# A change to a kernel

A Trainium2 kernel in Tile for eight cores. Each change is traced through the code before it is run; then its result is given, and at the end why.

## The inputs

From the reference program:

~~~python
kernel_name = 'mk_conv_attn_hybrid_d2_conv_nhwc768_r4_7e7bc7'
~~~

The reference program's inputs, by name, type and shape, before any split over the cores:

~~~text
x: bfloat16 [8, 32, 32, 192]
L0_conv_qkv_w: bfloat16 [192, 576]
L0_conv_qkv_b: bfloat16 [576]
L0_conv_proj_w: bfloat16 [192, 192]
L0_conv_proj_b: bfloat16 [192]
L0_conv_rel_pos_h: bfloat16 [63, 16]
L0_conv_rel_pos_w: bfloat16 [63, 16]
L1_attn_Wq: bfloat16 [192, 192]
L1_attn_bq: bfloat16 [192]
L1_attn_Wk: bfloat16 [192, 192]
L1_attn_bk: bfloat16 [192]
L1_attn_Wv: bfloat16 [192, 192]
L1_attn_bv: bfloat16 [192]
L1_ffn_W1: bfloat16 [16, 192, 192]
L1_ffn_b1: bfloat16 [16, 192]
L1_ffn_W2: bfloat16 [16, 192, 192]
L1_ffn_b2: bfloat16 [16, 192]
L1_ffn_Wg: bfloat16 [16, 192]
L1_ffn_bg: bfloat16 [16]
~~~

## The kernel

This version passes the check below. Parts that the changes do not touch are left out, as marked.

~~~python
import ml_dtypes
import numpy as np
from contextlib import ExitStack
import concourse.bass as bass
from concourse import mybir
from concourse.kernels.custom_comms.mesh import tile_mesh_allgather_device
BF = mybir.dt.bfloat16
F32 = mybir.dt.float32
U32 = mybir.dt.uint32
ACTF = mybir.ActivationFunctionType
OP = mybir.AluOpType
def input_shard_spec():
    return {"x": (("core_a", "core_b", "hbm"), None, None, None)}
def consts_np():
    c = {}
    c["ident"] = np.eye(128)
    oha = np.zeros((128, 8, 128))
    for kt in range(8):
        for q in range(128):
            m = (q % 4) * 4 + kt % 4
            for j in range(4):
                oha[32 * j + 16 + m, kt, q] = 1.0
# ... lines 23 to 52 left out
GROUP = [list(range(8))]
R_LO, R_HI = 1e-30, 1e25
def kernel(tc, ins, outs):
    nc = tc.nc
    V, S, G, T, SY = nc.vector, nc.scalar, nc.gpsimd, nc.tensor, nc.sync
# ... lines 58 to 60 left out
    with ExitStack() as es:
# ... lines 62 to 67 left out
        dp = es.enter_context(tc.tile_pool(name="dp", bufs=1, space=bass.MemoryType.DRAM))
        def sb(name, shape, dt=BF, tag=None):
            return big.tile(shape, dt, name=name, tag=tag or name)
        ph = {"on": True, "n": 0}
        def mtile(shape, dt, name):
            ph["n"] += 1
            if ph["on"] and ph["n"] % 3 == 0:
                return scp.tile(shape, dt, tag="m3", name=name)
            return mp.tile(shape, dt, tag="m", name=name)
        def m32(name="m"):
            return mtile([128, 512], F32, name)
        def m16(name="mb"):
            return mtile([128, 1024], BF, name)
        ses = es.enter_context(ExitStack())
        scp = ses.enter_context(tc.psum_pool(name="scp", bufs=1))
        mses = es.enter_context(ExitStack())
        mses.enter_context(tc.manual_schedule(engines={mybir.EngineType.PE}))
        xsb = sb("xsb", [128, 8, 192])
        xv = x[0].rearrange("h w c -> (h w) c").rearrange("(p t) c -> p t c", p=128)
        def const(name, shape):
            arr = cnp[name].astype(ml_dtypes.bfloat16)
            d = nc.inline_tensor(arr, name="c_" + name)
            t = cp.tile(shape, BF, name="k_" + name)
            return d, t
# ... lines 92 to 112 left out
        gmA = cp.tile([128, 192], F32, name="gmA")
        gmB = cp.tile([64, 192], F32, name="gmB")
# ... lines 115 to 121 left out
        eps5 = cp.tile([128, 1], F32, name="eps5")
        V.memset(eps5[:], 1e-5)
        wtmp = cp.tile([128, 1], F32, name="wtmp")
        S.preload_act_table_set("natural_log_exp_and_others")
        S.activation(wtmp[:], eps5[:], ACTF.Exp)
        ZZ = sb("ZZ", [128, 12288], tag="Z")
        ZA = ZZ[:, 0:8192].rearrange("p (a b c d e) -> p a b c d e", a=8, b=4, c=2, d=4)
        ZB = ZZ[:, 8192:12288].rearrange("p (a b c) -> p a b c", a=32, b=4)
        V.memset(ZZ[:, 8192:12288].bitcast(U32), 0)
        V.memset(ZZ[:, 0:4096].bitcast(U32), 0)
        def pad_alloc(name):
            pa = sb(name + "pA", [128, 3, 4, 32])
            pb = sb(name + "pB", [65, 3, 4, 32])
            G.memset(pa[:].rearrange("p g j c -> p (g j c)").bitcast(U32), 0)
            G.memset(pb[:].rearrange("p g j c -> p (g j c)").bitcast(U32), 0)
            return pa, pb
        def pad_fill(p, a, b, off):
            G.tensor_copy(p[0][:, :, :, 0:16], a[:, off:off + 192].rearrange("p (g j c) -> p g j c", g=3, j=4))
            G.tensor_copy(p[1][:, :, :, 0:16], b[:, off:off + 192].rearrange("p (g j c) -> p g j c", g=3, j=4))
# ... lines 141 to 143 left out
        mhalf = cp.tile([128, 8], F32, name="mhalf")
# ... lines 145 to 152 left out
        KV = sb("KV", [128, 6144], tag="X1")
# ... lines 154 to 161 left out
        ones1 = cp.tile([1, 128], BF, name="ones1")
        G.memset(ones1[:], 1.0)
        px = scp.tile([128, 1024], F32, tag="sc3", name="px")
# ... lines 165 to 170 left out
        def fill_rel():
            zc = sb("zc", [128, 2048], tag="X2")
            mh = scp.tile([128, 1024], F32, tag="sc2", name="mh")
# ... lines 174 to 191 left out
        stA = wk.tile([128, 2, 6], F32, tag="gst", name="gstA")
        stB = wk.tile([128, 2, 6], F32, tag="gst", name="gstB")
        gs = wk.tile([128, 4], F32, tag="gs", name="gs")
        for h in range(2):
            V.bn_stats(stA[:, h, :], xTA[:, h * 512:h * 512 + 512])
        mvA = wk.tile([128, 2], F32, tag="gmv", name="mvA")
# ... lines 198 to 200 left out
        mvB = wk.tile([128, 2], F32, tag="gmv", name="mvB")
# ... lines 202 to 206 left out
        gps = up.tile([128, 512], F32, tag="u", name="gps")
# ... lines 208 to 211 left out
        def norm_coef(n, ps, nm):
            g = wk.tile([128, 2], F32, tag="ngg", name="ngg" + nm)
            V.tensor_copy(g[0:n, :], ps)
            var = wk.tile([128, 1], F32, tag="ngv", name="ngv" + nm)
            V.scalar_tensor_tensor(var[0:n, :], g[0:n, 0:1], g[0:n, 0:1], g[0:n, 1:2], OP.mult, OP.subtract)
            lv = wk.tile([128, 1], F32, tag="ngl", name="ngl" + nm)
            S.activation(lv[0:n, :], var[0:n, :], ACTF.Ln, scale=-1.0, bias=eps5[0:n, :])
            rs = wk.tile([128, 1], F32, tag="ngr", name="ngr" + nm)
            S.activation(rs[0:n, :], lv[0:n, :], ACTF.Exp, scale=-0.5)
            nb = wk.tile([128, 1], F32, tag="ngb", name="ngb" + nm)
            V.scalar_tensor_tensor(nb[0:n, :], g[0:n, 0:1], -1.0, rs[0:n, :], OP.mult, OP.mult)
            return rs, nb
        wm = scp.tile([128, 1024], F32, tag="sc2", name="wm")
        def keep_warm(n, dst=None):
            d = wm if dst is None else dst
            for i in range(n):
                T.matmul(d[:, 0:512], lhsT=ident[:], rhs=w1A[:, 0:512], start=True, stop=True)
# ... lines 229 to 235 left out
        def q_alloc(nm):
            return [[[sb("%s%d%d%d" % (nm, v, a, b), [128, 3, 512], tag="Q%d%d" % (a, b + 2 * v)) for b in range(2)] for a in range(2)]
                    for v in range(2)]
        Qa = q_alloc("Qa")
        def proj_T(dst_ps, w, g, sA_, sB_, blk):
            c = slice(blk * 512, blk * 512 + 512)
            T.matmul(dst_ps, lhsT=w[0][:, g].rearrange("p j c -> p (j c)"), rhs=sA_[:, c], start=True, stop=False)
            T.matmul(dst_ps, lhsT=w[1][:, g].rearrange("p j c -> p (j c)"), rhs=sB_[:, c], start=False, stop=True)
        def k1(g, blk):
            c = slice(blk * 512, blk * 512 + 512)
            for v in range(2):
                ps = m32("k1ps")
                proj_T(ps[:], wk_[v], g, xnA, xnB, blk)
                V.tensor_tensor(Ka[v][:, g, c], ps[:], oh[v][:, c], OP.add)
        def q1_parts(g, blk, first=False):
# ... lines 251 to 253 left out
            def p0():
                ps = m32("q1ps")
                proj_T(ps[:], wq, g, xnA, xnB, blk)
                st["q"] = wk.tile([128, 512], BF, tag="qT", name="qT")
                ev(st["q"][:], ps[:])
# ... lines 259 to 275 left out
            def pb():
                qT = st["q"]
                rb = m32("rb")
                for qh in range(32):
                    rq = qT[:].rearrange("p (t q) -> p t q", t=4)[:, :, 4 * qh:4 * qh + 4]
                    ro = rb[:].rearrange("p (t q) -> p t q", t=4)[:, :, 4 * qh:4 * qh + 4]
                    T.matmul(ro, lhsT=ZB[:, qh].rearrange("p j m -> p (j m)"), rhs=rq, start=True, stop=True)
                st["w"] = wk.tile([128, 512], BF, tag="RW", name="RW")
                ev(st["w"][:], rb[:])
            return [p0, pb, lambda: pa(0), lambda: pa(1)]
        def vproj(dst, sA_, sB_, wvA, wvB, t0):
            ps = m32("vps")
            for u in range(2):
                c = slice((t0 + u) * 128, (t0 + u) * 128 + 128)
                o = ps[:, u * 192:u * 192 + 192]
                T.matmul(o, lhsT=sA_[:, c], rhs=wvA, start=True, stop=False)
                T.matmul(o, lhsT=sB_[:, c], rhs=wvB, start=False, stop=True)
            V.tensor_copy(dst[:, t0:t0 + 2, :, 0:16], ps[:, 0:384].rearrange("p (t h c) -> p t h c", t=2, h=12))
# ... lines 294 to 297 left out
        class Stream:
            def __init__(self):
                self.kind = {}
                self.cur = None
                self.pool = scp
                self.seq = [("sc2", 2, False), ("sc3", 2, True)]
                self.dense = False
                self.warm = (1, 0)
                self.hist = []
                self.ready = []
            def start(self, seq):
                self.flush()
                self.seq = seq
                self.warm = (2, 0)
            def bank(self, u):
                tag, w, _ = self.seq[0]
                if self.cur is None:
                    self.cur = self.pool.tile([128, w * 512], F32, tag=tag, name="sct")
                    self.pt = pp.tile([128, w * 512], BF, tag="P2", name="P")
                    self.units = []
                b = len(self.units)
                self.units.append((u, self.cur[:, b * 512:b * 512 + 512], self.pt[:, b * 512:b * 512 + 512]))
                if len(self.units) == w:
                    self.flush()
            def flush(self):
                if self.cur is None:
                    return
                w = len(self.units) * 512
                scores, scale, _ = self.kind[self.units[0][0][2]]
                if not self.seq[0][2]:
                    keep_warm(self.warm[1 if self.dense else 0], self.cur)
                scores(self.units)
                S.activation(self.pt[:, 0:w], self.cur[:, 0:w], ACTF.Exp, scale=scale)
                self.hist.append(self.units)
                self.cur = None
                end = self.seq[0][2]
                self.seq = self.seq[1:] + self.seq[:1]
                if end:
                    bgd.per += 1
                    u, bgd.urgent = bgd.urgent, []
                    self.emit_av(2)
                    for f in u:
                        f()
                    if bgd.two:
                        bgd.light(2)
                        bgd.dr += 1
                        self.dense = bgd.heavy(1 + bgd.dr % 2) > 0
                    else:
                        n = bgd.begin()
                        bgd.run(n)
                        self.dense = n > 0 and bgd.per % 2 == 0
            def emit_av(self, keep):
                while len(self.hist) > keep:
                    self.ready += self.hist.pop(0)
                while len(self.ready) >= 4 or (keep == 0 and self.ready):
                    k = self.ready[0][0][2]
                    b = [u for u in self.ready[:4] if u[0][2] == k]
                    self.kind[k][2](b)
                    self.ready = self.ready[len(b):]
            def drain(self):
                self.flush()
                self.emit_av(0)
                bgd.run_urgent()
        class Background:
            def __init__(self):
# ... lines 363 to 365 left out
                self.urgent = []
                self.two = False
                self.per = 0
                self.at = {}
                self.L, self.D = [], []
                self.dr = 0
                self.tail = False
                self.alt = False
                self.cur = None
            def ready(self, g):
                k, lag = g
                if k == "slot":
                    return len(free) > lag
                return k in self.at and self.per >= self.at[k] + lag
            def light(self, limit):
                n = 0
                for ch in self.L:
                    if n >= limit:
                        break
                    while ch and isinstance(ch[0], tuple) and self.ready(ch[0]):
                        ch.pop(0)
                    if ch and not isinstance(ch[0], tuple):
                        ch.pop(0)()
                        n += 1
                self.L = [c for c in self.L if c]
            def heavy(self, limit):
                n = 0
                while n < limit:
                    if self.cur is None:
                        c = [ch for ch in self.D if self.ready(ch[0])]
                        if not c:
                            return n
                        self.cur = c[0]
# ... lines 399 to 401 left out
                    n += 1
                    if not self.cur:
                        self.cur = None
                return n
            def run_urgent(self):
                u, self.urgent = self.urgent, []
                for f in u:
                    f()
            def add(self, fns, n):
                self.q += list(fns)
                self.rate = len(self.q) / float(max(n, 1))
            def begin(self):
                if not self.q:
                    self.credit = 0.0
                    return 0
                self.credit = min(self.credit + self.rate, 8.0)
                n = min(int(self.credit), 3)
                self.credit -= n
                return n
            def run(self, n):
                while self.q and n > 0:
                    if isinstance(self.q[0], tuple):
                        if self.q[0] not in done:
                            return
                        self.q.pop(0)
                        continue
                    self.q.pop(0)()
                    n -= 1
            def flush(self):
                self.run_urgent()
                while self.q:
                    f = self.q.pop(0)
                    if not isinstance(f, tuple):
                        f()
        free = [("X1", 0), ("X1", 1), ("X2", 0), ("X2", 1)]
        bgd = Background()
        rcall = sb("rcall", [128, 192], F32)
        def norm_o(g, n, U, O, rc, key):
            nt = n // 128
            ub = wk.tile([128, 512], BF, tag="ub", name="ub", bufs=6)
            V.tensor_copy(ub[:, 0:n], U[:, 0:n])
            def rest():
                tp = m16("utp")
                for tl in range(nt):
                    T.transpose(tp[:, tl * 128:(tl + 1) * 128], ub[:, tl * 128:(tl + 1) * 128], ident[:])
                tv = tp[:, 0:n].rearrange("p (t j c) -> p t j c", t=nt, j=4)
                r4 = rc.rearrange("p (t j o) -> p t j o", t=nt, j=4)
                V.reciprocal(r4, tv[:, :, :, 16:17])
                V.tensor_tensor(O[:, 0:nt, g * 64:(g + 1) * 64].rearrange("p t (j c) -> p t j c", j=4),
                                tv[:, :, :, 0:16], r4.to_broadcast([128, nt, 4, 16]), OP.mult)
                done.add(key)
                bgd.at[key] = bgd.per
            bgd.urgent.append(rest)
        FIRST = [(0, 0), (0, 1), (0, 2), (1, 0)]
        def make_av(kind, Va, blocks, Os, rc0):
            U = {}
            st = {"k": 0}
            def av(units):
                for i in range(max(len(u[0][1]) for u in units)):
                    for (u, _, p) in units:
                        j, segs, _k = u
                        if i >= len(segs):
                            continue
                        blk, g, kt = segs[i]
                        off, n = blocks[blk]
                        key = (blk, g)
                        shared = kind == 2 and key in FIRST
                        if key not in U:
                            if kind == 2:
                                if "t" not in st:
                                    st["t"] = up.tile([128, 512], F32, tag="u", name="U2")
                                h = st["k"] % 4
                                st["k"] += 1
                                U[key] = [st["t"][:, h * 128:h * 128 + 128], 0]
                            else:
                                U[key] = [up.tile([128, 512], F32, tag="u", name="U"), 0]
                        ent = U[key]
                        T.matmul(ent[0][32 * j:32 * j + 32, 0:n], lhsT=Va[:, kt, 4 * g + j, :], rhs=p[:, i * n:(i + 1) * n],
                                 start=(kt == 0 and (not shared or key == FIRST[0])), stop=(kt == 7 and (not shared or key == FIRST[-1])))
                        ent[1] += 1
                        if ent[1] == 32 and (not shared or key == FIRST[-1]):
                            for k2 in (FIRST if shared else [key]):
                                b2, gg = k2
                                c = rc0 + (blocks[b2][0] // 128) * 12 + gg * 4 * (n // 128)
                                norm_o(gg, n, U[k2][0], Os[b2], rcall[:, c:c + 4 * (n // 128)], (kind, b2, gg))
                                del U[k2]
            return av
        t1 = sb("t1", [128, 8, 192], F32)
        def layernorm(t, tts, dst):
            n = len(tts)
            mv = wk.tile([128, 4, 2], F32, tag="lmv", name="lmv")
            for i, tt in enumerate(tts):
                st = wk.tile([128, 6], F32, tag="lst", name="lst")
                V.bn_stats(st[:], t[:, tt, :])
                V.bn_aggr(mv[:, i, :], st[:])
            ve = wk.tile([128, 4], F32, tag="lve", name="lve")
            V.tensor_scalar(ve[:, 0:n], mv[:, 0:n, 1], 1e-5, None, OP.add)
            rs = wk.tile([128, 4], F32, tag="lrs", name="lrs")
            G.tensor_tensor(rs[:, 0:n], ve[:, 0:n], mhalf[:, 0:n], OP.pow)
            nb = wk.tile([128, 4], F32, tag="lnb", name="lnb")
            V.scalar_tensor_tensor(nb[:, 0:n], mv[:, 0:n, 0], -1.0, rs[:, 0:n], OP.mult, OP.mult)
            for i, tt in enumerate(tts):
                V.tensor_scalar(dst(i), t[:, tt, :], rs[:, i:i + 1], nb[:, i:i + 1], OP.mult, OP.add)
        def to_T(src, dA, dB, co, nt):
            tp = m16("ttp")
            n = nt * 128
            for tl in range(nt):
                T.transpose(tp[:, tl * 128:(tl + 1) * 128], src(tl)[:, 0:128], ident[:])
            for tl in range(nt):
                T.transpose(tp[0:64, 512 + tl * 128:512 + (tl + 1) * 128], src(tl)[:, 128:192], ident[:])
            c = slice(co, co + n)
            V.tensor_copy(dA[:, c], tp[:, 0:n])
            V.tensor_copy(dB[0:64, c], tp[0:64, 512:512 + n])
        W = {}
        tn = {}
        def post1_parts(blk, O):
            st = {}
            off, n = blocks1[blk]
            nt = n // 128
            t0 = off // 128
            def proj(tp):
                ps = m32("pjp")
                for u in range(2):
                    tl = tp * 2 + u
                    c = slice(tl * 128, tl * 128 + 128)
                    o = ps[:, u * 192:u * 192 + 192]
                    T.matmul(o, lhsT=oTA[:, c], rhs=W["pw"][0][:], start=True, stop=False)
                    T.matmul(o, lhsT=oTB[:, c], rhs=W["pw"][1][:], start=False, stop=True)
                tt = t0 + tp * 2
                V.tensor_tensor(t1[:, tt:tt + 2, :].rearrange("p a b -> p (a b)"), ps[:, 0:384],
                                xsb[:, tt:tt + 2, :].rearrange("p a b -> p (a b)"), OP.add)
            def ln():
                st["tn"] = wk.tile([128, 4, 192], BF, tag="tn", name="tn")
                layernorm(t1, [t0 + i for i in range(nt)], lambda i: st["tn"][:, i, :])
            def fin():
                if blk == 0:
                    tn["A"] = sb("tnA", [128, 1024], tag="xnA")
                    tn["B"] = sb("tnB", [65, 1024], tag="xnB")
                    G.memset(tn["B"][64:65, :], 1.0)
                to_T(lambda tl: st["tn"][:, tl, :], tn["A"], tn["B"], off, nt)
            return ([lambda: to_T(lambda tl: O[:, tl, :], oTA, oTB, 0, nt), lambda: None] + [lambda tp=tp: proj(tp) for tp in range(nt // 2)]
                    + [ln, lambda: None, lambda: None, fin, lambda: None])
        Q2, K2 = {}, {}
        def qk2_parts(blk):
            off, n = blocks1[blk]
            half = off // 512
            def one(g, which):
                if half not in Q2:
                    Q2[half] = sb("Q2_%d" % half, [128, 3, 512], tag="Q0%d" % (half * 2))
                    K2[half] = sb("K2_%d" % half, [128, 3, 512], tag="Q1%d" % (half * 2))
                w, d = (W["k2"], K2) if which == "k" else (W["q2"], Q2)
                ps = m32("qk2")
                c = slice(off, off + n)
                T.matmul(ps[:, 0:n], lhsT=w[0][:, g].rearrange("p j c -> p (j c)"), rhs=tn["A"][:, c], start=True, stop=False)
                T.matmul(ps[:, 0:n], lhsT=w[1][:, g].rearrange("p j c -> p (j c)"), rhs=tn["B"][:, c], start=False, stop=True)
                V.tensor_copy(d[half][:, g, off % 512:off % 512 + n], ps[:, 0:n])
            r = []
            for g in range(3):
                r.append(lambda g=g: one(g, "k"))
                r.append(lambda g=g: one(g, "q"))
                if g == 0:
                    for tp in range(n // 256):
                        r.append(lambda tp=tp: vproj(Va2, tn["A"], tn["B"], W["v2"][0][:], W["v2"][1][:], off // 128 + tp * 2))
            return r
        blocks1 = {0: (0, 512), 1: (512, 256), 2: (768, 256)}
        def scores1(units):
            for i in range(max(len(u[0][1]) for u in units)):
                for (u, o, _) in units:
                    j, segs, _k = u
                    if i >= len(segs):
                        continue
                    blk, g, kt = segs[i]
                    off, n = blocks1[blk]
                    r = slice(64 * (j // 2), 64 * (j // 2) + 64)
                    T.matmul(o[:, i * n:(i + 1) * n], lhsT=Ka[j % 2][r, g, kt * 128:kt * 128 + 128],
                             rhs=Qa[j % 2][kt // 4][off // 512][r, g, off % 512:off % 512 + n], start=True, stop=True)
        O1 = {b: sb("O1_%d" % b, [128, n // 128, 192]) for b, (_, n) in blocks1.items()}
        sm = Stream()
        sm.kind[1] = (scores1, 1.0, make_av(1, Va1, blocks1, O1, 0))
        k1(0, 0)
        keep_warm(3)
        for f in q1_parts(0, 0, True):
            f()
            keep_warm(3)
        def wload(name, wap, bap):
            a = sb(name + "A", [128, 192])
            b = sb(name + "B", [65, 192])
            SY.dma_start(out=a[:], in_=wap[0:128, :])
            SY.dma_start(out=b[0:64, :], in_=wap[128:192, :])
            SY.dma_start(out=b[64:65, :], in_=bap[:].unsqueeze(0))
            return a, b
        def load_w(n):
            if n[-1] == "1":
                ab = sb(n + "s", [128, 24, 192], tag="X2")
            else:
                ab = sb(n + "s", [128, 12288], tag="Z")[:, 0:4608].rearrange("p (a b) -> p a b", a=24)
            a, b = ab[:, 0:16, :], ab[:, 16:24, :]
            SY.dma_start(out=a, in_=ins[n][:, 0:128, :].rearrange("e h d -> h e d"))
            for hf in range(2):
                SY.dma_start(out=b[64 * hf:64 * hf + 64, :, :], in_=ins[n][8 * hf:8 * hf + 8, 128:192, :].rearrange("e h d -> h e d"))
            return a, b
        def loads2():
            W["pw"] = wload("pw", ins["L0_conv_proj_w"], ins["L0_conv_proj_b"])
            W["q2s"] = wload("q2", ins["L1_attn_Wq"], ins["L1_attn_bq"])
            W["k2s"] = wload("k2", ins["L1_attn_Wk"], ins["L1_attn_bk"])
            W["v2"] = wload("v2", ins["L1_attn_Wv"], ins["L1_attn_bv"])
            W["wg"] = sb("wgs", [16, 192])
            SY.dma_start(out=W["wg"][:], in_=ins["L1_ffn_Wg"][:, :])
            W["1s"] = load_w("L1_ffn_W1")
            for n in ("b1", "b2"):
                W[n] = sb(n + "s", [16, 192])
# ... lines 613 to 615 left out
            io_d = nc.inline_tensor(np.tile(np.arange(16, dtype=np.float32), (128, 1)), name="c_iota")
            W["iota"] = cp.tile([128, 16], F32, name="iota16")
            SY.dma_start(out=W["iota"][:], in_=io_d[:])
            W["q2"] = pad_alloc("wq2")
            W["k2"] = pad_alloc("wk2")
            pad_fill(W["q2"], W["q2s"][0], W["q2s"][1], 0)
            pad_fill(W["k2"], W["k2s"][0], W["k2s"][1], 0)
        loads2()
        xnd = [dp.tile([128, 1024], BF, name="xndA"), dp.tile([64, 1024], BF, name="xndB")]
# ... lines 625 to 627 left out
        W2p = sb("W2p", [128, 24, 192])
        def wt_parts(key, name, dst):
            def get():
                return W[key]
            def pA(i0):
                ps = m16("wtp")
                fa = get()[0].rearrange("p e d -> p (e d)")
                for u in range(4):
                    T.transpose(ps[:, u * 128:u * 128 + 128], fa[:, (i0 + u) * 128:(i0 + u + 1) * 128], ident[:])
                V.tensor_copy(dst[:, i0:i0 + 4, 0:128], ps[:, 0:512].rearrange("p (a b) -> p a b", a=4))
            def pB(i0):
                ps = m16("wtp")
                fb = get()[1].rearrange("p e d -> p (e d)")
                for u in range(4):
                    T.transpose(ps[:, u * 128:u * 128 + 128], fb[:, (i0 + u) * 128:(i0 + u + 1) * 128], ident[:])
                V.tensor_copy(dst[:].rearrange("p (hf i) c -> p i hf c", hf=2)[:, i0:i0 + 4, :, 128:192],
                              ps[:, 0:512].rearrange("p (i hf c) -> p i hf c", i=4, hf=2))
            return [lambda i0=i0: pA(i0) for i0 in range(0, 24, 4)] + [lambda i0=i0: pB(i0) for i0 in range(0, 12, 4)]
        wgA = sb("wgA", [128, 16])
        wgB = sb("wgB", [128, 16])
        def wg_trans():
            ps = m16("wgp")
            T.transpose(ps[:, 0:16], W["wg"][:, 0:128], ident[0:16, 0:16])
            T.transpose(ps[:, 16:32], W["wg"][:, 64:192], ident[0:16, 0:16])
            V.tensor_copy(wgA[:], ps[:, 0:16])
            V.tensor_copy(wgB[:], ps[:, 16:32])
        wvA, wvB = w1A[:, 384:576], w1B[:, 384:576]
        vp = [lambda t0=t0: vproj(Va1, xnA, xnB, wvA, wvB, t0) for t0 in (0, 2, 4, 6)]
        wt1 = wt_parts("1s", "L1_ffn_W1", W1p)
        wt2 = wt_parts("2s", "L1_ffn_W2", W2p)
        nop = lambda: None
        qa, qb = q1_parts(1, 0), q1_parts(2, 0)
        qc, qd, qe = q1_parts(0, 1), q1_parts(1, 1), q1_parts(2, 1)
        prep = {
            (0, 0): [vp[0], lambda: k1(0, 1), vp[1], qa[0], vp[2], qa[1], vp[3], qa[2], lambda: k1(1, 0), qa[3], lambda: k1(1, 1)],
            (0, 1): [qb[0], lambda: k1(2, 0), qb[1], qb[2], lambda: k1(2, 1), qb[3]],
            (0, 2): [qc[0], qd[0], qc[1], qc[2], qd[1], qc[3], qd[2], qd[3]],
        }
        late = [qe[0], nop] + qe[1:] + [(1, 0, 2)] + post1_parts(0, O1[0]) + qk2_parts(0) + [lambda: W.__setitem__("2s", load_w("L1_ffn_W2"))] + [(1, 1, 2)] + post1_parts(1, O1[1]) + qk2_parts(1)
        for blk in range(3):
            n = blocks1[blk][1]
            m = 512 // n
            if blk == 1:
                bgd.add(late, 22)
            for g in range(3):
                if blk == 0:
                    bgd.add(prep[(blk, g)], 7)
                for k0 in range(0, 8, m):
                    for j in (0, 2, 1, 3):
                        sm.bank((j, [(blk, g, kt) for kt in range(k0, k0 + m)], 1))
        blocks2 = {b: (128 * b, 128) for b in range(8)}
        def scores2(units):
            for i in range(max(len(u[0][1]) for u in units)):
                for (u, o, _) in units:
                    j, segs, _k = u
                    if i >= len(segs):
                        continue
                    blk, g, kt = segs[i]
                    off, n = blocks2[blk]
                    r = slice(32 * j, 32 * j + 32)
                    k4 = (kt % 4) * 128
                    T.matmul(o[:, i * n:(i + 1) * n], lhsT=K2[kt // 4][r, g, k4:k4 + 128],
                             rhs=Q2[off // 512][r, g, off % 512:off % 512 + n], start=True, stop=True)
        O2 = {b: sb("O2_%d" % b, [128, n // 128, 192]) for b, (_, n) in blocks2.items()}
        sm.kind[2] = (scores2, float(1.0 / np.sqrt(192.0)), make_av(2, Va2, blocks2, O2, 96))
        sm.flush()
        sm.flush()
        ses.close()
        ph["on"] = False
        ses = es.enter_context(ExitStack())
        scp = ses.enter_context(tc.psum_pool(name="scp2", bufs=1))
        sm.pool = scp
        moe_t = scp.tile([128, 512], F32, tag="moe", name="moe_t")
        sm.start([("sA", 2, False), ("sB", 2, True)])
        moe_ps = moe_t
        rh = sb("rh", [128, 16, 192], tag="KO")
        res, hpre = rh[:, 0:8, :], rh[:, 8:16, :]
        every = sb("every", [128, 8, 1536], tag="Z")
        hx = sb("hx", [128, 8, 256], tag="hx")
        W["sel"] = sb("sel", [16, 16, 128], tag="sel")
        sel_d = nc.inline_tensor(cnp["sel"].astype(ml_dtypes.bfloat16), name="c_sel")
        SY.dma_start(out=W["sel"][:].rearrange("a b c -> a (b c)"), in_=sel_d[:])
        xslot = {}
        mout = []
        gdone = set()
        def ffn(tt, last=False):
            st = {}
            def trans3(src):
                tp = m16("t3")
                for s, c0 in enumerate((0, 128, 64)):
                    T.transpose(tp[:, s * 128:(s + 1) * 128], src[:, c0:c0 + 128], ident[:])
                Sx = wk.tile([128, 3, 128], BF, tag="Sx", name="Sx", bufs=4)
                V.tensor_copy(Sx[:].rearrange("p a b -> p (a b)"), tp[:, 0:384])
                return Sx
            def mask_mult(tg):
                Sx, M = st["S"], st["M"]
                for x in ("X1", "X2"):
                    if x not in xslot:
                        xslot[x] = sb("mT" + x, [128, 2, 8, 3, 128], tag=x)
                st["slot"] = free.pop(0)
                mT = xslot[st["slot"][0]][:, st["slot"][1]]
                Mv = M[:].rearrange("p (m two) t -> p m two t", two=2)
                def mul(r, s, par):
                    k = r.stop - r.start
                    V.tensor_tensor(mT[r, :, s, :], Sx[r, s, :].unsqueeze(1).to_broadcast([k, 8, 128]), Mv[r, :, par, :], OP.mult)
                mul(slice(0, 128), 0, 0)
                mul(slice(0, 64), 1, 0)
                mul(slice(64, 128), 1, 1)
                mul(slice(0, 128), 2, 1)
                st["mT"] = mT
                if tt in mout:
                    mout.remove(tt)
            def moe(k0, k1_, Wp, bs):
                mT = st["mT"]
                if k0 == 0:
                    st["ps"] = moe_ps
                    if bgd.tail:
                        bgd.alt = not bgd.alt
                        if bgd.alt:
                            st["ps"] = up.tile([128, 512], F32, tag="u", name="moe_u")
                o = st["ps"][:, 0:192]
                for k in range(k0, k1_):
                    T.matmul(o, lhsT=mT[:, k // 3, k % 3, :], rhs=Wp[:, k, :], start=(k == 0), stop=False)
                if k1_ == 24:
                    free.append(st["slot"])
                    T.matmul(o, lhsT=st["maskT"][:], rhs=bs[:], start=False, stop=True)
            def load_M():
                M = wk.tile([128, 16, 128], BF, tag="M", name="M", bufs=3)
                d = st["md"]
                ts = d.tensor if hasattr(d, "tensor") else d
                SY.dma_start(out=M[:], in_=bass.AP(ts, d.offset, [[0, 128], [128, 16], [1, 128]]))
                st["M"] = M
                mout.append(tt)
                assert len(mout) <= 3
            def a0d():
                V.tensor_tensor(t1[:, tt, :], t1[:, tt, :], O2[tt][:, 0, :], OP.add)
                tx = wk.tile([128, 256], BF, tag="tnx", name="tnx")
                layernorm(t1, [tt], lambda i: tx[:, 0:192])
                V.tensor_copy(tx[:, 192:256], tx[:, 0:64])
                st["tx"] = tx
            def a0p():
                st["S"] = trans3(st["tx"])
            def a1a():
                Sx = st["S"]
                lp = m32("lg")
                o = lp[:, 0:16]
                T.matmul(o, lhsT=Sx[:, 0, :], rhs=wgA[:], start=True, stop=False)
                T.matmul(o, lhsT=Sx[64:128, 2, :], rhs=wgB[64:128, :], start=False, stop=False)
                T.matmul(o, lhsT=ones1[:], rhs=W["bg"][:], start=False, stop=True)
                lg = wk.tile([128, 16], F32, tag="lgs", name="lgs")
                V.tensor_copy(lg[:], o)
                mk = wk.tile([128, 16], BF, tag="mk", name="mk")
                mx = wk.tile([128, 8], F32, tag="mx", name="mx")
                ix = wk.tile([128, 8], U32, tag="ix", name="ix")
                V.max_with_indices(mx[:], ix[:], lg[:])
                xf = wk.tile([128, 1], F32, tag="xf", name="xf")
                V.tensor_copy(xf[:], ix[:, 0:1])
                V.tensor_scalar(mk[:], W["iota"][:], xf[:], None, OP.is_equal)
                st["mk"] = mk
            def a1b():
                mtp = m16("mtp")
                T.transpose(mtp[0:16, 0:128], st["mk"][:], ident[:])
                maskT = wk.tile([16, 128], BF, tag="maskT%d" % tt, name="maskT", bufs=1)
                V.tensor_copy(maskT[:], mtp[0:16, 0:128])
                st["maskT"] = maskT
                if last:
                    M = wk.tile([128, 16, 128], BF, tag="M", name="M", bufs=3)
                    for h in range(2):
                        mb = scp.tile([128, 1024], F32, tag=("sA", "sB")[h], name="mb")
                        for e in range(8):
                            T.matmul(mb[:, e * 128:(e + 1) * 128], lhsT=W["sel"][:, h * 8 + e, :], rhs=maskT[:], start=True, stop=True)
                        S.copy(M[:, h * 8:h * 8 + 8, :].rearrange("p e t -> p (e t)"), mb[:])
                    st["M"] = M
                else:
                    d = dp.tile([16, 128], BF, tag="md%d" % tt, name="md%d" % tt)
                    SY.dma_start(out=d[:], in_=maskT[:])
                    st["md"] = d[:]
                    load_M()
            def m1(k0):
                moe(k0, k0 + 6, W1p, W["b1"])
                if k0 == 18:
                    bgd.at[("h", tt)] = bgd.per
                    if last or bgd.tail:
                        gdone.add(tt)
                        bgd.at[("g", tt)] = bgd.per
                        S.activation(hx[:, tt, 0:192], st["ps"][:, 0:192], ACTF.Gelu)
                        S.activation(hx[:, tt, 192:256], st["ps"][:, 0:64], ACTF.Gelu)
                        st["dup"] = True
                    else:
                        V.tensor_copy(hpre[:, tt, :], st["ps"][:, 0:192])
            def b0():
                if "dup" not in st:
                    (V if bgd.tail else G).tensor_copy(hx[:, tt, 192:256], hx[:, tt, 0:64])
                st["S"] = trans3(hx[:, tt, :])
            def dense(f):
                f.dense = True
                return f
            def m2(k0):
                moe(k0, k0 + 6, W2p, W["b2"])
                if k0 == 18:
                    bgd.at[("r", tt)] = bgd.per
                    V.tensor_tensor(res[:, tt, :], st["ps"][:, 0:192], t1[:, tt, :], OP.add)
            return {"a0d": a0d, "a0p": a0p, "a1a": a1a, "a1b": a1b, "ld": (load_M if not last else nop),
                    "x1": lambda: mask_mult("X1"), "m1": [dense(lambda k0=k0: m1(k0)) for k0 in (0, 6, 12, 18)],
                    "b0": b0, "x2": lambda: mask_mult("X2"), "m2": [dense(lambda k0=k0: m2(k0)) for k0 in (0, 6, 12, 18)]}
        def gelu(t0, t1_):
            S.activation(hx[:, t0:t1_, 0:192], hpre[:, t0:t1_, :], ACTF.Gelu)
        ov = out[:, :, :, :].rearrange("r h w c -> r (h w c)").rearrange("r (p f) -> p r f", p=128)
        def gather(t0, t1_):
            c = slice(t0 * 192, t1_ * 192)
            tile_mesh_allgather_device(tc, every[:, :, c], res[:, t0:t1_, :].rearrange("p t c -> p (t c)"), "R p f -> S p R f",
                                       replica_groups=GROUP)
            SY.dma_start(out=ov[:, :, c], in_=every[:, :, c])
        def merge(*ls):
            r = []
            n = max(len(l) for l in ls)
            for i in range(n):
                for l in ls:
                    if i < len(l):
                        r.append(l[i])
            return r
        def banks(segs):
            for k0 in range(0, len(segs), 4):
                for j in range(4):
                    sm.bank((j, segs[k0:k0 + 4], 2))
        def pairs(first, k0, k1_):
            return [(b, g, kt) for (b, g) in first for kt in range(k0, k1_)]
        F = {t: ffn(t, t == 7) for t in range(8)}
        def mark(f, key):
            def g():
                f()
                bgd.at[key] = bgd.per
            return g
        bgd.add([(1, 2, 2)] + post1_parts(2, O1[2]) + qk2_parts(2), 6)
        banks(pairs(FIRST[:2], 0, 4) + pairs(FIRST[:2], 4, 6))
        banks(pairs(FIRST[2:], 0, 4) + pairs(FIRST[2:], 4, 6))
        bgd.flush()
        bgd.two = True
        sm.warm = (2, 0)
        keep_warm(8, m32("kw"))
        for k in ("go", ("h", -1), ("h", -2), ("r", -1), ("r", -2)):
            bgd.at[k] = bgd.per
        bgd.L.append([wg_trans])
        bgd.D.append([("go", 0)] + wt1)
        bgd.D.append([("go", 0)] + wt2)
        def gelus(c, n):
            for t in range(c, c + n):
                if t in gdone:
                    return
            gelu(c, c + n)
            if not bgd.tail:
                keep_warm(10, m32("kw"))
            for t in range(c, c + n):
                gdone.add(t)
                bgd.at[("g", t)] = bgd.per
        def chain_a(t):
            f = F[t]
            return [((2, t, 2), 0), mark(f["a0d"], ("a0", t)), (("a0", t), 2 if t < 7 else 1), f["a0p"], f["a1a"], mark(f["a1b"], ("m", t)),
                    (("m", t), 3 if t < 7 else 1), ("slot", 0), mark(f["x1"], ("x1", t))]
        def chain_c(t):
            f = F[t]
            return [(("h", t), 0), f["ld"], (("g", t), 2 if t < 4 else 1), f["b0"], ("slot", 0), mark(f["x2"], ("x2", t))]
        def chain_d(t):
            f = F[t]
            d = Chain([(("x1", t), 2)] + f["m1"]), Chain([(("x2", t), 2)] + f["m2"])
            d[0].rank, d[1].rank = (0, t), (1, t)
            return d
        banks(pairs(FIRST, 6, 8))
        for b in range(1, 8):
            t = b - 1
            bgd.L = [chain_a(t)] + bgd.L
            if t in (1, 3):
                bgd.L.append([(("h", t), 1), lambda t=t: gelus(t - 1, 2)])
            bgd.L.append(chain_c(t))
            d1, d2 = chain_d(t)
            bgd.D.append(d1)
            bgd.D.append(d2)
            for g in range(1 if b == 1 else 0, 3):
                banks(pairs([(b, g)], 0, 8))
        sm.drain()
        def flag_sum():
            V.tensor_reduce(bsum[:], badall[:].rearrange("p r f -> p (r f)"), mybir.AxisListType.X, OP.add)
            V.tensor_copy(bsumb[:], bsum[:])
            ps = m32("fl")
            T.matmul(ps[0:1, 0:1], lhsT=bsumb[:], rhs=onesc[:], start=True, stop=True)
            V.tensor_copy(flag[:], ps[0:1, 0:1])
        bgd.tail = True
        F[7]["a0d"]()
        bgd.at[("a0", 7)] = bgd.per
        ok = wk.tile([128, 192], F32, tag="ok", name="ok", bufs=1)
        gsum = wk.tile([128, 1], F32, tag="gsum", name="gsum", bufs=1)
        bad = wk.tile([128, 16], BF, tag="bad", name="bad", bufs=1)
        V.tensor_scalar(ok[:], rcall[:], R_LO, None, OP.is_gt)
        V.scalar_tensor_tensor(ok[:], rcall[:], R_HI, ok[:], OP.is_lt, OP.mult, accum_out=gsum[:])
        V.tensor_scalar(bad[:], gsum[:].to_broadcast([128, 16]), 192.0, None, OP.not_equal)
        badall = wk.tile([128, 8, 16], BF, tag="badall", name="badall", bufs=1)
        tile_mesh_allgather_device(tc, badall[:], bad[:], "R p f -> S p R f", replica_groups=GROUP)
        bsum = wk.tile([128, 1], F32, tag="bsum", name="bsum", bufs=1)
        bsumb = wk.tile([128, 1], BF, tag="bsumb", name="bsumb", bufs=1)
        flag = wk.tile([1, 1], mybir.dt.int32, tag="flag", name="flag", bufs=1)
        onesc = cp.tile([128, 1], BF, name="onesc")
        V.memset(onesc[:], 1.0)
        bgd.L = [chain_a(7)[2:]] + bgd.L
        for t in range(4, 7):
            bgd.L.append([(("h", t), 0), lambda t=t: gelus(t, 1)])
        bgd.L.append(chain_c(7)[2:])
        d1, d2 = chain_d(7)
        bgd.D = sorted(bgd.D + [d1, d2], key=lambda c: c.rank)
        gs_ = [(0, 4), (4, 6)]
        n = 0
        while bgd.L or bgd.D or bgd.cur:
            bgd.per += 1
            n += 1
            assert n < 200
            bgd.light(3)
            bgd.heavy(2 if ("m", 7) in bgd.at and ("x1", 7) not in bgd.at else 1)
            if gs_ and all(("r", t) in bgd.at for t in range(*gs_[0])):
                gather(*gs_.pop(0))
        for g in gs_:
            gather(*g)
        flag_sum()
        gather(6, 8)
        ses.close()
        mses.close()
        fr = nc.values_load(flag[0:1, 0:1])
        with tc.If(fr > 0), ExitStack() as fes:
            scp = fes.enter_context(tc.psum_pool(name="scp3", bufs=1))
            xnA = sb("xnA3", [128, 1024], tag="xnA")
            xnB = sb("xnB3", [65, 1024], tag="xnB")
# ... lines 957 to 963 left out
            ZZ = sb("ZZ3", [128, 12288], tag="Z")
            ZA = ZZ[:, 0:8192].rearrange("p (a b c d e) -> p a b c d e", a=8, b=4, c=2, d=4)
            ZB = ZZ[:, 8192:12288].rearrange("p (a b c) -> p a b c", a=32, b=4)
            V.memset(ZZ[:].bitcast(U32), 0)
            KV = sb("KV3", [128, 6144], tag="X1")
# ... lines 969 to 980 left out
            def exact(head, tt, score, scale, Va, dst):
                ps = scp.tile([128, 1024], F32, tag="sc2", name="xs")
                for a in range(2):
                    score(ps[:, a * 512:a * 512 + 512], head // 4, slice(32 * (head % 4), 32 * (head % 4) + 32), tt, a)
                mx = wk.tile([128, 1], F32, tag="xmx", name="xmx")
                V.tensor_reduce(mx[:], ps[:], mybir.AxisListType.X, OP.max)
                nm = wk.tile([128, 1], F32, tag="xnm", name="xnm")
                V.tensor_scalar(nm[:], mx[:], -scale, None, OP.mult)
                P = pp.tile([128, 1024], BF, tag="P2", name="xP")
                S.activation(P[:], ps[:], ACTF.Exp, scale=scale, bias=nm[:])
                tp = m16("xtp")
                for kt in range(8):
                    T.transpose(tp[:, kt * 128:kt * 128 + 128], P[:, kt * 128:kt * 128 + 128], ident[:])
                PT = pp.tile([128, 1024], BF, tag="P2", name="xPT")
                V.tensor_copy(PT[:], tp[:])
                o = up.tile([128, 512], F32, tag="u", name="xo")
                for kt in range(8):
                    T.matmul(o[:, 0:32], lhsT=PT[:, kt * 128:kt * 128 + 128], rhs=Va[:, kt, head, :], start=(kt == 0), stop=(kt == 7))
                rc = wk.tile([128, 1], F32, tag="xrc", name="xrc")
                V.reciprocal(rc[:], o[:, 16:17])
                V.tensor_scalar(dst, o[:, 0:16], rc[:], None, OP.mult)
            def xs1(o, g, r, tt, a):
                c = (tt % 4) * 128
                j = r.start // 32
                rr = slice(64 * (j // 2), 64 * (j // 2) + 64)
                T.matmul(o, lhsT=Qa[j % 2][a][tt // 4][rr, g, c:c + 128], rhs=Ka[j % 2][rr, g, a * 512:a * 512 + 512], start=True, stop=True)
            def xs2(o, g, r, tt, a):
                c = (tt % 4) * 128
                T.matmul(o, lhsT=Q2[tt // 4][r, g, c:c + 128], rhs=K2[a][r, g, :], start=True, stop=True)
            for tt in range(8):
                blk = 0 if tt < 4 else 1 + (tt - 4) // 2
                for h in range(12):
                    exact(h, tt, xs1, 1.0, Va1, O1[blk][:, tt - blocks1[blk][0] // 128, h * 16:h * 16 + 16])
            Q2.clear()
            K2.clear()
            for blk in range(3):
                for f in post1_parts(blk, O1[blk]) + qk2_parts(blk):
                    f()
            for tt in range(8):
                for h in range(12):
                    exact(h, tt, xs2, float(1.0 / np.sqrt(192.0)), Va2, O2[tt][:, 0, h * 16:h * 16 + 16])
            moe_ps = scp.tile([128, 512], F32, tag="moe", name="moe3")
            rh = sb("rh3", [128, 16, 192], tag="KO")
            res, hpre = rh[:, 0:8, :], rh[:, 8:16, :]
            every = sb("every3", [128, 8, 1536], tag="Z")
            hx = sb("hx3", [128, 8, 256], tag="hx")
            xslot.clear()
            bgd.tail = False
            for tt in range(8):
                f = ffn(tt)
                for k in ("a0d", "a0p", "a1a", "a1b", "x1"):
                    f[k]()
                for m in f["m1"]:
# ... lines 1034 to 1041 left out
~~~

## The check

Each version is built for the chip and then run in the instruction-level simulator with its race detector on. The run must end, and the outputs must be finite and agree with the reference within bounds. A version can fail by a data race, a semaphore race, a deadlock, NaN or inf, wrong values, a read of memory that it has not written, or a refusal by the build. The simulator fills memory that was never written with NaN and refuses most reads of bytes that still belong to an earlier tile. Tile gives a tile its slot at its first write; tiles of one tag take their slots in the order in which the code first writes them, while other ready work may be reordered; a deadlock over slots is found when the kernel is built.

## Change 1, to the kernel above

~~~diff
--- before.py
+++ after.py
@@ -452,7 +452,7 @@
                 done.add(key)
                 bgd.at[key] = bgd.per
             bgd.urgent.append(rest)
-        FIRST = [(0, 0), (0, 1), (0, 2), (1, 0)]
+        FIRST = [[(0, 0), (0, 1), (0, 2), (1, 0)], [(1, 1), (1, 2), (2, 0), (2, 1)]]
         def make_av(kind, Va, blocks, Os, rc0):
             U = {}
             st = {"k": 0}
@@ -465,9 +465,15 @@
                         blk, g, kt = segs[i]
                         off, n = blocks[blk]
                         key = (blk, g)
-                        shared = kind == 2 and key in FIRST
+                        sh = [l for l in FIRST if key in l] if kind == 2 else []
+                        sh = sh[0] if sh else None
                         if key not in U:
-                            if kind == 2:
+                            if sh is FIRST[1]:
+                                if "t2" not in st:
+                                    st["t2"] = scp.tile([128, 512], F32, tag="m3", name="U3")
+                                h = sh.index(key)
+                                U[key] = [st["t2"][:, h * 128:h * 128 + 128], 0]
+                            elif kind == 2:
                                 if "t" not in st:
                                     st["t"] = up.tile([128, 512], F32, tag="u", name="U2")
                                 h = st["k"] % 4
@@ -477,10 +483,12 @@
                                 U[key] = [up.tile([128, 512], F32, tag="u", name="U"), 0]
                         ent = U[key]
                         T.matmul(ent[0][32 * j:32 * j + 32, 0:n], lhsT=Va[:, kt, 4 * g + j, :], rhs=p[:, i * n:(i + 1) * n],
-                                 start=(kt == 0 and (not shared or key == FIRST[0])), stop=(kt == 7 and (not shared or key == FIRST[-1])))
+                                 start=(kt == 0 and (not sh or key == sh[0])), stop=(kt == 7 and (not sh or key == sh[-1])))
                         ent[1] += 1
-                        if ent[1] == 32 and (not shared or key == FIRST[-1]):
-                            for k2 in (FIRST if shared else [key]):
+                        if ent[1] == 32 and (not sh or key == sh[-1]):
+                            if sh is FIRST[1]:
+                                bgd.at["U3"] = bgd.per
+                            for k2 in (sh or [key]):
                                 b2, gg = k2
                                 c = rc0 + (blocks[b2][0] // 128) * 12 + gg * 4 * (n // 128)
                                 norm_o(gg, n, U[k2][0], Os[b2], rcall[:, c:c + 4 * (n // 128)], (kind, b2, gg))
@@ -663,7 +671,7 @@
             (0, 1): [qb[0], lambda: k1(2, 0), qb[1], qb[2], lambda: k1(2, 1), qb[3]],
             (0, 2): [qc[0], qd[0], qc[1], qc[2], qd[1], qc[3], qd[2], qd[3]],
         }
-        late = [qe[0], nop] + qe[1:] + [(1, 0, 2)] + post1_parts(0, O1[0]) + qk2_parts(0) + [lambda: W.__setitem__("2s", load_w("L1_ffn_W2"))] + [(1, 1, 2)] + post1_parts(1, O1[1]) + qk2_parts(1)
+        late = [qe[0], nop] + qe[1:] + [(1, 0, 2)] + post1_parts(0, O1[0]) + qk2_parts(0) + [lambda: W.__setitem__("2s", load_w("L1_ffn_W2"))] + [(1, 1, 2)] + post1_parts(1, O1[1]) + qk2_parts(1) + [wg_trans] + wt1
         for blk in range(3):
             n = blocks1[blk][1]
             m = 512 // n
@@ -692,14 +700,8 @@
         sm.kind[2] = (scores2, float(1.0 / np.sqrt(192.0)), make_av(2, Va2, blocks2, O2, 96))
         sm.flush()
         sm.flush()
-        ses.close()
         ph["on"] = False
-        ses = es.enter_context(ExitStack())
-        scp = ses.enter_context(tc.psum_pool(name="scp2", bufs=1))
-        sm.pool = scp
-        moe_t = scp.tile([128, 512], F32, tag="moe", name="moe_t")
-        sm.start([("sA", 2, False), ("sB", 2, True)])
-        moe_ps = moe_t
+        sm.start([("sc2", 2, False), ("sc3", 2, True)])
         rh = sb("rh", [128, 16, 192], tag="KO")
         res, hpre = rh[:, 0:8, :], rh[:, 8:16, :]
         every = sb("every", [128, 8, 1536], tag="Z")
@@ -709,6 +711,11 @@
         SY.dma_start(out=W["sel"][:].rearrange("a b c -> a (b c)"), in_=sel_d[:])
         xslot = {}
         mout = []
+        mbank = {}
+        def get_moe():
+            if "t" not in mbank:
+                mbank["t"] = scp.tile([128, 512], F32, tag="m3", name="moe_t")
+            return mbank["t"]
         gdone = set()
         def ffn(tt, last=False):
             st = {}
@@ -740,7 +747,7 @@
             def moe(k0, k1_, Wp, bs):
                 mT = st["mT"]
                 if k0 == 0:
-                    st["ps"] = moe_ps
+                    st["ps"] = get_moe()
                     if bgd.tail:
                         bgd.alt = not bgd.alt
                         if bgd.alt:
@@ -793,7 +800,7 @@
                 if last:
                     M = wk.tile([128, 16, 128], BF, tag="M", name="M", bufs=3)
                     for h in range(2):
-                        mb = scp.tile([128, 1024], F32, tag=("sA", "sB")[h], name="mb")
+                        mb = scp.tile([128, 1024], F32, tag=("sc2", "sc3")[h], name="mb")
                         for e in range(8):
                             T.matmul(mb[:, e * 128:(e + 1) * 128], lhsT=W["sel"][:, h * 8 + e, :], rhs=maskT[:], start=True, stop=True)
                         S.copy(M[:, h * 8:h * 8 + 8, :].rearrange("p e t -> p (e t)"), mb[:])
@@ -858,18 +865,14 @@
                 f()
                 bgd.at[key] = bgd.per
             return g
-        bgd.add([(1, 2, 2)] + post1_parts(2, O1[2]) + qk2_parts(2), 6)
-        banks(pairs(FIRST[:2], 0, 4) + pairs(FIRST[:2], 4, 6))
-        banks(pairs(FIRST[2:], 0, 4) + pairs(FIRST[2:], 4, 6))
+        bgd.add(merge([(1, 2, 2)] + post1_parts(2, O1[2]) + qk2_parts(2), [nop, nop, nop, nop] + wt2), 11)
+        for l in FIRST:
+            banks(pairs(l, 0, 6))
         bgd.flush()
         bgd.two = True
         sm.warm = (2, 0)
-        keep_warm(8, m32("kw"))
         for k in ("go", ("h", -1), ("h", -2), ("r", -1), ("r", -2)):
             bgd.at[k] = bgd.per
-        bgd.L.append([wg_trans])
-        bgd.D.append([("go", 0)] + wt1)
-        bgd.D.append([("go", 0)] + wt2)
         def gelus(c, n):
             for t in range(c, c + n):
                 if t in gdone:
@@ -883,7 +886,7 @@
         def chain_a(t):
             f = F[t]
             return [((2, t, 2), 0), mark(f["a0d"], ("a0", t)), (("a0", t), 2 if t < 7 else 1), f["a0p"], f["a1a"], mark(f["a1b"], ("m", t)),
-                    (("m", t), 3 if t < 7 else 1), ("slot", 0), mark(f["x1"], ("x1", t))]
+                    (("m", t), 3 if t < 7 else 1), ("slot", 0), ("U3", 0), mark(f["x1"], ("x1", t))]
         def chain_c(t):
             f = F[t]
             return [(("h", t), 0), f["ld"], (("g", t), 2 if t < 4 else 1), f["b0"], ("slot", 0), mark(f["x2"], ("x2", t))]
@@ -892,18 +895,20 @@
             d = Chain([(("x1", t), 2)] + f["m1"]), Chain([(("x2", t), 2)] + f["m2"])
             d[0].rank, d[1].rank = (0, t), (1, t)
             return d
-        banks(pairs(FIRST, 6, 8))
+        for l in FIRST:
+            banks(pairs(l, 6, 8))
         for b in range(1, 8):
             t = b - 1
             bgd.L = [chain_a(t)] + bgd.L
             if t in (1, 3):
-                bgd.L.append([(("h", t), 1), lambda t=t: gelus(t - 1, 2)])
+                bgd.L.append([(("h", t - 1), 1), (("h", t), 1), lambda t=t: gelus(t - 1, 2)])
             bgd.L.append(chain_c(t))
             d1, d2 = chain_d(t)
             bgd.D.append(d1)
             bgd.D.append(d2)
-            for g in range(1 if b == 1 else 0, 3):
-                banks(pairs([(b, g)], 0, 8))
+            for g in range(3):
+                if (b, g) not in FIRST[0] + FIRST[1]:
+                    banks(pairs([(b, g)], 0, 8))
         sm.drain()
         def flag_sum():
             V.tensor_reduce(bsum[:], badall[:].rearrange("p r f -> p (r f)"), mybir.AxisListType.X, OP.add)
@@ -1019,7 +1024,7 @@
             for tt in range(8):
                 for h in range(12):
                     exact(h, tt, xs2, float(1.0 / np.sqrt(192.0)), Va2, O2[tt][:, 0, h * 16:h * 16 + 16])
-            moe_ps = scp.tile([128, 512], F32, tag="moe", name="moe3")
+            mbank.clear()
             rh = sb("rh3", [128, 16, 192], tag="KO")
             res, hpre = rh[:, 0:8, :], rh[:, 8:16, :]
             every = sb("every3", [128, 8, 1536], tag="Z")
~~~

### Trace

1. Hunks in order.
 - FIRST becomes two lists of four keys.
 - make_av: keys of FIRST[1] go to a new tile U3, pool scp, tag "m3", four 128-column slices. start/stop and the 32-count test use the key's own list, and `bgd.at["U3"]` is set.
 - late gains wg_trans and wt1.
 - The closing of scp and opening of scp2 go. The stream keeps sc2/sc3, and the moe tile moves to "m3" through get_moe.
 - The last mask broadcast uses sc2/sc3.
 - The queue after blk 2 merges in wt2. The FIRST banks run 0..6 per list, and a keep_warm and the old wt chains go.
 - chain_a gains ("U3", 0). The gelus chains gain the (h, t-1) gate. The last FIRST loop and the b loop change.
 - The fallback clears mbank.

2. Does U3 accumulate correctly? `start=(kt == 0 and (not sh or key == sh[0]))` fires only for (1,1), kt 0, once per j. Output partitions are 32j..32j+31, so each j is its own quadrant. The Trainium skill's PSUM page says a start clears the bank's bits on the quadrants written, and a matmul without it overwrites where the bit is clear. `pairs(l, 0, 6)` puts (1,1) kt 0 first in each j's list, and av loops i outside units. (1,2), (2,0) and (2,1) therefore find clear bits on disjoint columns. Phase 2 (kt 6, 7) issues no start into U3. The sums hold.

3. Is any slice read before it is complete? norm_o runs when (2,1) reaches 32. Phase 2 has 8 segments in two groups; the last is (2,0) 6,7 and (2,1) 6,7, so its final matmul is i=3, j=3. The other keys are complete by then. The slice is `sh.index(key)*128`; the rcall column formula is untouched.

4. The old bank, U2: FIRST[0] takes st["k"] 0..3, then (2,2) takes 0, (3,0) takes 1. Those keys run one after another, and (2,2) starts only after FIRST[0] is finished and its copies are issued. No open sum loses its bits.

5. Are Q2/K2 ready for the early scores? late has 40 + 10 = 50 entries, rate 50/22 = 2.27 per period. Blocks 1 and 2 give 24 periods. (1,1,2) is done near period 14; the 15 entries of post1(1)/qk2(1) come before wg_trans and wt1, so they end near period 21. FIRST keys at kt 0..5 need K2 columns 0..767 and Q2[0]: all written. kt 6, 7 come after `bgd.flush()`, which empties post1(2)/qk2(2). flush ignores tuples, but (1,2,2) finishes within the first few of the 12 FIRST periods.

6. wt operands: W["1s"] is filled in loads2, W["2s"] in late before wt2 is reached. flush runs both before `bgd.two`, ahead of every m1. W2s takes tag "Z" after qe's reads of ZA/ZB; every is first written in gather, later than wt2. mT on "X2" is written after wt1. W1p's declaration is left out, so its tag is not judged.

7. "m3" slot order: mtile users end at `ph["on"] = False`, then U3, then moe_t. Could a moe matmul precede U3's last read in program order? `bgd.at["U3"]` is set in the call that issues the norm_o copies, and x1 waits for it, with m1 two periods behind x1. That closes it. The U3 gate follows ("slot", 0); could the slot be taken in between? Number period 1 as the first group of (2,2): emit_av sets U3 there before light runs, and x1 comes at 9 at the earliest. No.

8. ub has bufs=6. FIRST[0]'s four copies are issued at period -1 and their transposes at 0; FIRST[1]'s four at 1, transposes at 2. At most four are open.

9. Fewer periods (32 in the b loop): does `assert len(mout) <= 3` hold? light(2) by hand, newest chain first:
 - a1b of 1, 0, 2 at periods 6, 7, 8: mout 3. x1 of 1, 0, 2 at 9, 10, 11: mout 0.
 - m1(1) goes first, from 11, h1=13; m1(0) ends at 15. This inversion is what the added (h, t-1) gate covers.
 - a1b(3) and ld(1) at 14, ld(0) at 16: mout 3. x1(3) at 17: 2. gelus(0,2) at 17.
 - a1b(4) at 20: 3, then x2(0): 2. ld(2) at 21: 3. x2(1) at 22, x1(4) at 23: 1.
 - ld(3) at 24, a1b(5) at 26: 3, then x2(2): 2. It never reaches four. (The body of heavy is partly left out; one function per count is taken from `n += 1`.)

10. Can gelus(2,2) be cut by the tail, leaving ("g", 2) unset and `assert n < 200` tripping? h2=18, h3=21, so gelus runs at 23, and the tail begins after 32. In the tail, the last M at about 35 finds mout [4, 6], so the third M slot is free. Four mT slots suffice: m1(1) frees one at 13, before the fifth request.

11. Dependencies of the chains: (2,1,2) and (2,2,2) are set by rest after the other groups of the same b, since (2,2) comes after (2,0), (2,1). a0d reads complete O2. `sorted(... c.rank)` now sees only Chain objects, because the plain wt lists are gone.

12. Pools: the stream's pool is still scp; mb's [128,1024] F32 fits the two-bank sc2/sc3 tiles, after sm.drain. The single close of ses comes before mses, as the removed first close did while mses was open. PSUM need does not grow: sc2, sc3, m3 replace sA, sB, moe at the same widths. In the fallback get_moe reads the rebound scp (scp3) and mbank is empty, so a fresh m3 tile is made there; `ph["on"]` is off, so nothing else uses it.

13. The removed keep_warm only wrote a scratch tile that nobody reads. The removed wg_trans chain is replaced in late, before any a1a reads wgA.

14. Weighing: no fault was found. The riskiest access is the first moe matmul into the m3 bank that held U3, closed by ("U3", 0) ahead of x1. Remaining doubt lies in W1p's unseen tag and the light schedule's exact count, which touches three but not four. The forecast is a pass.

Verdict before the run: it passes the check (chance of passing: 82 in 100).

### Result

The version passed the check.

## Why change 1 passed

A near version read memory that it had not written, or went out of bounds:

~~~text
concourse.bass_interp.WorkerFailure: Worker process crashed during simulation: 1 (exit code 1), 2 (exit code 1), 3 (exit code 1), 4 (exit code 1), 5 (exit code 1), 6 (exit code 1), 7 (exit code 1), 8 (exit code 1)
Worker 1 raised RuntimeError: Attempt to read data for sbuf tensor rh_2163 (id: 233) accessed memory that's potentially conflicting with
- KO_179 (line 70, id: 30)
~~~

From that version to this one:

~~~diff
--- before.py
+++ after.py
@@ -902,5 +902,5 @@
             bgd.L = [chain_a(t)] + bgd.L
             if t in (1, 3):
-                bgd.L.append([(("h", t), 1), lambda t=t: gelus(t - 1, 2)])
+                bgd.L.append([(("h", t - 1), 1), (("h", t), 1), lambda t=t: gelus(t - 1, 2)])
             bgd.L.append(chain_c(t))
             d1, d2 = chain_d(t)
~~~

The easiest place to break was the pair of gelus chains. `gelu(c, c + n)` reads `hpre[:, t0:t1_, :]` for two tiles in one activation, and `hpre` is the upper half of `rh`, which takes tag "KO". Each tile's `hpre` columns are written only by its own `m1` at `k0 == 18`, which also sets `bgd.at[("h", tt)]`.

Light work put newer chains first before the change too (`bgd.L = [chain_a(t)] + bgd.L`). What the change adds is that all groups of `b == 1` now lie in `FIRST`, so the loop issues no banks there, and tile 1's chain is put ahead of tile 0's before another period runs. `m1` of tile 1 can then run before `m1` of tile 0. A gate on ("h", t) alone then lets the two-tile Gelu be emitted while tile 0's half is unwritten. Those bytes still belong to the earlier "KO" tile.

The near version differs only in that gate, and its message says so: a read of `rh_2163` meets `KO_179`. The message names the tile, not the instruction, but the printed code reads `rh` in two places only: `gather` reads `res` after each tile's `m2` has written it, so the reader is the Gelu on `hpre`. `(("h", t - 1), 1)` closes it. The deciding rule, that most reads of bytes still belonging to an earlier tile are refused, comes from the check and the message.

The starting kernel gates on ("h", t) alone as well; there tile 1's chain joins only after the two groups of `b == 1`, and `wt1` and `wt2` stand first in `bgd.D`, which probably kept `m1` in number order (no trace of that order is printed).

On a chip. No chip run of this version is shown, and a pass in the simulator leaves that open.

The trace in hindsight. Step 9 decided it: it found tile 1's `m1` ahead of tile 0's and named the added ("h", t-1) gate as the cover, which the near version's message bears out. It did not say what the read would meet, the old "KO" bytes, and step 14 ranked the m3 bank as riskiest instead.

Step 4 holds: U2's reuse rests on the sequence of keys. Step 5's 40 + 10 entries, with its 15 among the 40, recount correctly; the 40 rests on `qe` having four parts, as `return [p0, pb, lambda: pa(0), lambda: pa(1)]` shows. 

Steps 9 and 10 rest on the partly left-out `heavy`; step 6 leaves `W1p` unjudged. The pass settles the `W1p` doubt and the `mout` assertion for the simulator.

To carry over. When a change reorders or tightens queued work, check every instruction that reads several tiles' slices at once: each slice's producer needs its own gate unless the code otherwise issues it first, since a gate on the highest-numbered one holds only while that one runs last.
